# A change to a kernel

A Trainium2 kernel in raw Bass. Each change is traced through the code before it is run; then its result is given, and at the end why.

## The inputs

From the reference program:

~~~python
kernel_name = 'mk_macaron_d2_jaxref_r8_7416b0'
~~~

The reference program's inputs, by name, type and shape:

~~~text
L0_attn_x: float32 [4, 1024, 128]
L0_attn_Wq: float32 [128, 128]
L0_attn_bq: float32 [128]
L0_attn_Wk: float32 [128, 128]
L0_attn_bk: float32 [128]
L0_attn_Wv: float32 [128, 128]
L0_attn_bv: float32 [128]
L0_attn_Wo: float32 [128, 128]
L0_attn_bo: float32 [128]
L0_attn_projection: float32 [16, 32, 8]
L0_ffn_expert_sel: float32 [32, 128]
L0_ffn_keys: float32 [32, 128, 64]
L0_ffn_values: float32 [32, 64, 128]
L1_attn_P_q: float32 [16, 128, 64]
L1_attn_P_k: float32 [16, 128, 64]
L1_attn_P_v: float32 [16, 128, 64]
L1_attn_P_o: float32 [16, 128, 64]
L1_ffn_Wg: float32 [128, 8]
L1_ffn_W1: float32 [8, 128, 512]
L1_ffn_b1: float32 [8, 512]
L1_ffn_W2: float32 [8, 512, 128]
L1_ffn_b2: float32 [8, 128]
~~~

## The kernel

This version passes the check below. Parts that the changes do not touch are left out, as marked.

~~~python
from contextlib import ExitStack
from dataclasses import dataclass
from typing import Callable
import concourse.bass as bass
from concourse import mybir
F32 = mybir.dt.float32
F32R = mybir.dt.float32r
BF16 = mybir.dt.bfloat16
I32 = mybir.dt.int32
U32 = mybir.dt.uint32
ALU = mybir.AluOpType
ACT = mybir.ActivationFunctionType
AX = mybir.AxisListType
P = 128
BATCH, SEQ = 4, 1024
T = BATCH * SEQ
NT = T // P
BT = 4
BLK = BT * P
NB = T // BLK
LN_EPS = 1e-5
E0, F0, TOP0 = 32, 64, 4
NF0 = E0 * F0 // P
H0, HD0, FEAT0 = 16, 8, 32
# ... lines 25 to 41 left out
ROWS = E1 * REGION + BLK
# ... lines 43 to 46 left out
class Stage:
    S: dict
    tensor: Callable
    scalar: Callable
    vector: Callable
# ... lines 52 to 57 stand in the diff
    vector: Callable
def build(nc, I, out):
    top = ExitStack()
# ... lines 61 to 73 stand in the diff
    w32_mem = ExitStack()
# ... lines 75 to 78 left out
    hg = sb("hg", [P, 2, BLK], F32)
# ... lines 80 to 84 left out
    HID = 5
    hidden = raw_flat[:, 0:HID * BLK].rearrange("p (s n) -> p s n", n=BLK)
# ... lines 87 to 90 left out
    later = sb("later", [P, T], F32, later_mem)
# ... lines 92 to 94 left out
    ident = sb("ident", [P, P], F32)
    before = sb("before", [P, P], BF16)
# ... lines 97 to 100 left out
    sel32 = sb("sel32", [P, E0], F32)
# ... lines 102 to 105 left out
    kept_nb, kept_rs = sb("kept_nb", [P, NT], F32), sb("kept_rs", [P, NT], F32)
# ... lines 107 to 119 left out
    xn = ed[:, 0]
    oT = ed[:, 1].rearrange("p t d -> p (t d)")
    psum = top.enter_context(nc.psum_tensor("psum", [P, 8, BLK], F32))
    def bank(k):
        return psum[:, k, :]
    def tiles(k):
        return psum[:, k, :].rearrange("p (t d) -> p t d", t=BT)
    def blk(i, n=BLK):
        return bass.ds(i * n, n)
    def spread_gates(pe, dst, i):
        for t in range(BT):
            one = gate[:, bass.ds(i * BT + t, 1), :].rearrange("p a e -> p (a e)")
            for c in range(P // E0):
                last = pe.matmul(dst[c * E0:(c + 1) * E0, t * P:(t + 1) * P], one, ident[:], start=True, stop=True)
        return last
    x_in = I["L0_attn_x"].rearrange("b s d -> (b s) d").rearrange("(t p) d -> p t d", p=P)
    out_v = out.rearrange("b s d -> (b s) d").rearrange("(t p) d -> p t d", p=P)
    spare_v, spare_p = sb("spare_v", [P, 1], F32), sb("spare_p", [P, 1], F32)
# ... lines 138 to 140 left out
    def ln_step(e, i, k, step, xn_ready, nt=BT):
        xn = ed[:].rearrange("p k t d -> p (k t) d")
# ... lines 143 to 188 left out
        for _ in range(3):
# ... lines 190 to 208 left out
    def split_pe(pe, S, beside=None):
# ... lines 210 to 223 left out
    wo0 = sb("wo0", [P, P], F32, scope)
# ... lines 225 to 251 left out
    k_sum, k_root, rn = (sb(n, [P, BT * H0], F32, scope) for n in ("k_sum", "k_root", "rn"))
    q_norm, q_den, q_num = sb("q_norm", [P, 2, BLK], F32, scope), sb("q_den", [P, BLK], F32, scope), sb("q_num", [P, BLK], F32, scope)
# ... lines 254 to 259 left out
    f_dnh, f_dnl, f_dn = wreg[:, 2, :], wreg[:, 3, :], w32[:, 2, :]
    NV = H1 * DK
    q_h, q_l, k_h, k_l = (wreg[:, 2 + k // 2, (k % 2) * NV:(k % 2 + 1) * NV] for k in range(4))
    v_h, v_l = (wreg[:, 0, k * NV:(k + 1) * NV] for k in range(2))
    o_dn = w32[:, 1, 0:NV]
    def dealt(w):
        return w.rearrange("p (j k e) -> p j k e", j=NF0, e=E0)
    def setup():
        XL = 4
        x_load, w_load, p_load = [sem(f"x_load{k}") for k in range(XL)], sem("w_load"), sem("p_load")
# ... lines 270 to 275 left out
        S = {n: sem("op_" + n) for n in names}
# ... lines 277 to 279 left out
        B_X, B_L, B_P, B_M, B_W, B_V = (0, 1), (2, 3), 4, 5, 6, 7
        HALF = NB // 2
        gtok, left = choice_rooms()
        xT = later[:]
        weights = ((dealt(f_uph), dealt(f_upl), rawU[:].rearrange("p e (j k) -> p j k e", j=NF0)),
                   (f_dnh.rearrange("p (j d) -> p j d", j=NF0), f_dnl.rearrange("p (j d) -> p j d", j=NF0), rawD[:]),
                   (w0[:, 0], w0[:, 1], rawA[:]))
# ... lines 287 to 429 left out
            def normalise(i):
                act.wait_ge(S["set"], i // HALF + 1)
                wait_past(act, S["xT_done"], i - 1)
                for t in range(BT):
                    at = i * BT + t
                    last = act.activation(ed[:, i % 2, t, :], x[:, at, :], ACT.Identity, bias=kept_nb[:, at:at + 1],
                                          scale=kept_rs[:, at:at + 1])
                last.then_inc(S["xn_ready"], 1)
# ... lines 438 to 441 left out
            def squash(i):
                act.wait_ge(S["logit_done"], i + 1)
                wait_past(act, S["gate_set"], i - ROOMS + 1)
                act.activation(gtok[i % ROOMS][:, :, 0:E0], bank(B_L[i % 2])[:, 0:P].rearrange("p (t e) -> p t e", t=BT), ACT.Sigmoid
                               ).then_inc(S["gate_in"], 1)
# ... lines 447 to 492 left out
        def choose(dve, k, parts=(0, 1, 2)):
            if 0 in parts:
                dve.wait_ge(S["gate_in"], k + 1)
            choose_gates(dve, k, S, gtok[k % ROOMS], left, parts)
        def late_dve(dve, i, j):
            if CHOSEN + i < NB and j in (6, 8, 10):
                choose(dve, CHOSEN + i, (j // 2 - 3,))
# ... lines 500 to 533 left out
    GW = E0 + 8 - TOP0
    ROOMS, CHOSEN = 3, 5
    FILL = -1.0
    def product3(pe, dst, wh, wl, i, start=True, stop=True):
# ... lines 538 to 540 left out
    def wait_past(e, semaphore, count):
        if not isinstance(count, int) or count > 0:
            e.wait_ge(semaphore, count)
    def choice_rooms():
        some = row[:].rearrange("p s c w -> p (s c w)")
        rooms = [some[:, a * BT * GW:(a + 1) * BT * GW].rearrange("p (t e) -> p t e", t=BT) for a in range(ROOMS + 1)]
        return rooms[:ROOMS], rooms[ROOMS]
    def choose_gates(dve, k, S, gtok, left, parts=(0, 1, 2)):
# ... lines 549 to 563 left out
            dve.tensor_tensor(gate[:, blk(k, BT), :], gtok[:, :, 0:E0], left[:, :, 0:E0], ALU.subtract).then_inc(S["gate_set"], 1)
# ... lines 565 to 573 left out
    RAW_AT = 2 * P
# ... lines 575 to 605 left out
        raw = found[:, RAW_AT:RAW_AT + BT * E1].rearrange("p (t e) -> p t e", t=BT)
# ... lines 607 to 657 left out
        at = i * BT + t
        last = act.activation(row_of(i)[:, t, :, 0:P], x[:, at:at + 1, :].to_broadcast([P, 2, P]), ACT.Identity,
                              bias=kept_nb[:, at:at + 1], scale=kept_rs[:, at:at + 1])
# ... lines 661 to 777 left out
        act.activation(raw_q, raw_q, ACT.Copy, scale=-LOGIT_SCALE).then_inc(H["q_scaled"], 1)
# ... lines 779 to 797 left out
    MOE_AT = 7
# ... lines 799 to 817 left out
    def gated(ph, ahead, choose_late, nf, up, dn, scale):
        names = ["up_done", "g_done", "g_copied", "hg_done", "hi_done", "lo_dve", "lo_pool", "dn_done", "oT_ready",
                 "back_done", "added", "xn_ready", "xT_done", "xh_done", "xl_done", "step", "blanked"]
        S = {n: sem(f"{ph}_{n}") for n in names}
        B_UP, B_G, B_OUT, B_BACK, B_XT = (0, 1, 3), 2, (4, 7), 5, 6
# ... lines 823 to 850 left out
        def next_xT(pe, i):
            pe.wait_ge(S["xn_ready"], i + 1)
            wait_past(pe, S["xl_done"], i)
            for t in range(BT):
                last = pe.transpose(tiles(B_XT)[:, t, :], xn[:, t, :], ident[:])
            last.then_inc(S["xT_done"], 1)
        def next_high(act, i):
            act.wait_ge(S["xT_done"], i + 1)
            act.activation(xh[:, blk(i)], bank(B_XT), ACT.Copy).then_inc(S["xh_done"], 1)
        def add_residual(dve, i):
            dve.wait_ge(S["back_done"], i + 1)
            xb = x[:, blk(i, BT), :]
            dve.tensor_tensor(xb, xb, tiles(B_BACK), ALU.add).then_inc(S["added"], 1)
        def normalise(dve, i, k):
            if k == 0:
                dve.wait_ge(S["added"], i + 1)
            if k == LN_STEPS - 1 and i > 0:
                dve.wait_ge(S["xT_done"], i)
            ln_step(dve, i, k, S["step"], S["xn_ready"])
        def next_low(dve, i):
            dve.wait_ge(S["xh_done"], i + 1)
            dve.tensor_tensor(xl[:, blk(i)], bank(B_XT), xh[:, blk(i)].bitcast(F32),
                              ALU.subtract).then_inc(S["xl_done"], 1)
        def late_pe(pe):
            next_xT(pe, NB - 1)
        def late_act(act):
            next_high(act, NB - 1)
        def late_dve(dve, n):
            if n == 0:
                add_residual(dve, NB - 1)
            elif n <= LN_STEPS:
                normalise(dve, NB - 1, n - 1)
            elif n == LN_STEPS + 1:
                next_low(dve, NB - 1)
# ... lines 885 to 937 left out
        def scalar(act):
            def copy_gates(i):
                act.wait_ge(S["g_done"], i + 1)
                wait_past(act, S["hg_done"], (i - 1) * nf)
                act.activation(r[:, i % 2, :], bank(B_G), ACT.Copy).then_inc(S["g_copied"], 1)
# ... lines 943 to 1002 left out
        def gpsimd(pool):
            def low(i, j, first):
# ... lines 1005 to 1008 left out
                pool.tensor_tensor(hl[:, j % SLOTS, :], kept[n % len(kept)], hh[:, j % SLOTS, :].bitcast(F32),
                                   ALU.subtract).then_inc(S["lo_pool"], 1)
# ... lines 1011 to 1015 left out
        def sync(sp):
# ... lines 1017 to 1023 stand in the diff
        if first:
# ... lines 1025 to 1030 stand in the diff
        gtok, left = (r[:, a, 0:BT * GW].rearrange("p (t e) -> p t e", t=BT) for a in range(2))
        B_UP, B_G, B_OUT, B_TURN, B_R = (0, 1, 2), 3, (4, 7), 5, 6
# ... lines 1033 to 1053 left out
        def col(w, j):
# ... lines 1055 to 1060 stand in the diff
                last.then_inc(S["routed"], 1)
            def gates_of(i):
                wait_past(pe, S["g_copied"], i)
                if first:
                    pe.wait_ge(S["gate_set"], i + 1)
                else:
                    pe.wait_ge(ahead["p_kept"], i // (NB // BATCH) + 1)
                spread_gates(pe, bank(B_G), i).then_inc(S["g_done"], 1)
# ... lines 1069 to 1080 stand in the diff
                pe.wait_ge(S["oT_ready"], k + 1)
                wait_past(pe, S["xT_copied"], k)
                if first:
                    pe.wait_ge(S["gate_in"], min(k + 2, NB))
# ... lines 1085 to 1087 left out
            def turn_x(k):
                pe.wait_ge(S["added"], k + 1)
# ... lines 1090 to 1100 left out
            def count(k):
                pe.wait_ge(S["pick_step"], COUNT_AT * (k + 1))
                chosen = m16[:, :, blk(k, BT)].rearrange("p (c e) t -> p e c t", c=2)
                w = 2 * E1 * BT
# ... lines 1105 to 1119 stand in the diff
                    if first and j == ROUTE and i < NB - 1:
                        route(i + 1)
# ... lines 1122 to 1134 left out
            pe.wait_ge(S["g_copied"], NB)
            count_all(pe, S)
        def scalar(act):
# ... lines 1138 to 1144 stand in the diff
                act.activation(oT, bank(B_OUT[k % 2]), ACT.Copy, scale=scale).then_inc(S["oT_ready"], 1)
            def copy_xT(k):
                act.wait_ge(S["xT_done"], k + 1)
                wait_past(act, S["logit_done"], k)
                act.activation(xT, bank(B_TURN), ACT.Copy).then_inc(S["xT_copied"], 1)
            def squash(i):
                act.wait_ge(S["routed"], i + 1)
# ... lines 1152 to 1164 stand in the diff
                        squash(i + 1)
                    for k in blocks_at(i, j, COPY):
                        copy_xT(k)
                    for k in blocks_at(i, j, ROOT):
                        deviation(act, k, S)
# ... lines 1170 to 1176 left out
            if first:
                act.wait_ge(M["split"], E1)
                act.wait_ge(S["gate_set"], NB)
# ... lines 1180 to 1184 left out
        def vector(dve):
            def apply_gates(i, j):
                n = i * nf + j
                dve.wait_ge(S["up_done"], n + 1)
# ... lines 1189 to 1195 stand in the diff
                    last = dve.tensor_tensor(out, raw, gates_now, ALU.mult)
                last.then_inc(S["hid_done"], 1)
            def add_residual(k):
                dve.wait_ge(S["back_done"], k + 1)
                xb = x[:, blk(k, BT), :]
                dve.tensor_tensor(xb, xb, tiles(B_TURN), ALU.add).then_inc(S["added"], 1)
# ... lines 1202 to 1204 left out
            def choose(i, parts=(0, 1, 2)):
                if 0 in parts:
                    dve.wait_ge(S["gate_in"], i + 1)
                    wait_past(dve, S["step"], NORMS * (i - 1))
                choose_gates(dve, i, S, gtok, left, parts)
# ... lines 1210 to 1216 stand in the diff
                        apply_gates(i, j)
                    if i == 0 and closing:
                        closing.vector(dve, j)
# ... lines 1220 to 1237 left out
            dve.tensor_tensor(L, L, kept_rs[:].unsqueeze(2).to_broadcast([P, NT, E1]), ALU.mult).then_inc(S["logits_scaled"], 1)
            positions(dve, S)
        def gpsimd(pool):
            def paced(k, m):
                return min(nf * (k + 1) + PLACE + 2 + m * nf // 8, NB * nf)
            if first:
                moe_low(pool, M, 0)
            else:
                pool.wait_ge(ahead["blanked"], 16 * (ROWS // BLK))
            for k in range(NB):
# ... lines 1248 to 1253 stand in the diff
        def sync(sp):
            if first:
                moe_load(sp, M)
                sp.wait_ge(S["dn_done"], NB * nf)
                heads_load(sp, H, S)
        S["heads"] = H
        return Stage(S, tensor, scalar, vector, gpsimd, sync)
    UNROLL = SEQ // BLK
    KVN = P + 1 + HPC
    NORMS = 8
    def measure_step(dve, k, n, S):
# ... lines 1265 to 1294 left out
    def deviation(act, k, S):
        act.wait_ge(S["step"], NORMS * k + 2)
        act.activation(rs[:], mv[:, :, 1], ACT.Sqrt, bias=ln_eps[:]).then_inc(S["root"], 1)
# ... lines 1298 to 1303 left out
    def linear_kv(ahead, late):
        names = ("kv_done", "f_done", "biased", "squared", "reduced", "rooted", "n_set", "inv", "spread", "scaled", "f_ready", "cleared",
                 "sums_done", "fin_step", "y_ready", "turned", "kept", "summed", "ks_read", "w_load")
        S = {n: sem(f"a0_{n}") for n in names}
        B_F, B_KV, B_X, B_T = (0, 1, 2), (3, 4), (5, 6), 7
# ... lines 1309 to 1315 left out
        STEPS = NB + UNROLL + 2
# ... lines 1317 to 1385 left out
        def sync(sp):
            sp.wait_ge(ahead["dn_done"], NB * NF0)
            values = I["L0_ffn_values"].rearrange("e (j k) d -> k e j d", j=NF0)
            for k in range(P // E0):
                sp.dma_start(f_dn.rearrange("p (j d) -> p j d", j=NF0)[k * E0:(k + 1) * E0], values[k]
                             ).then_inc(S["w_load"], 16)
            sp.wait_ge(S["w_load"], 16 * (P // E0))
# ... lines 1393 to 1425 left out
            dve.tensor_scalar(kv_flat[:, b, :], bank(B_T)[:, 2 * P:2 * P + 2], YAT_EPS, None, ALU.mult).then_inc(S["ks_read"], 1)
        def end_pe(pe, i):
# ... lines 1428 to 1432 left out
        def end_dve(dve, i):
# ... lines 1434 to 1438 left out
        def vector(dve):
            def bias(i, a):
# ... lines 1441 to 1486 left out
            for i in range(NB + 2):
# ... lines 1488 to 1520 left out
                for b in batch_at(i, KEEP):
                    if b < BATCH - 1:
                        keep(dve, b)
                for b in batch_at(i, SPREAD):
                    if b < BATCH - 2:
                        spread_dve(dve, b)
# ... lines 1527 to 1541 stand in the diff
                product3(pe, bank(B_Q), w0[:, 0, 0], w0[:, 1, 0], i).then_inc(S["q_done"], 1)
# ... lines 1543 to 1550 left out
            def attend(i, k):
                if k == 0:
                    pe.wait_ge(S["relu_done"], NCH * (i + 1))
                    wait_past(pe, S["num_set"], i)
# ... lines 1555 to 1560 left out
                last.then_inc(S["den_done" if k else "num_done"], 1)
# ... lines 1562 to 1611 stand in the diff
                wait_past(act, S["nn_done"], i)
                act.activation(q_sq, bank(B_Q), ACT.Square, bias=bcol[:, 0:1]).then_inc(S["squared"], 1)
            def root(i):
                act.wait_ge(S["nn_done"], i + 1)
                wait_past(act, S["n_set"], i)
                act.activation(q_raw, bank(B_Q), ACT.Sqrt).then_inc(S["rooted"], 1)
            def features(i, c):
                n = i * NCH + c
                act.wait_ge(S["s_done"], n + 1)
# ... lines 1621 to 1664 stand in the diff
                dve.wait_ge(S["num_done"], i + 1)
                wait_past(dve, S["o_ready"], i)
                dve.scalar_tensor_tensor(q_num[:], q_norm[:, i % 2, :], kv_flat[:, i // UNROLL, 0:1], bank(B_NUM), ALU.mult, ALU.add
                                         ).then_inc(S["num_set"], 1)
            def denominator(i):
                dve.wait_ge(S["den_done"], i + 1)
                wait_past(dve, S["d_turned"], i)
                dve.scalar_tensor_tensor(q_den[:], q_norm[:, i % 2, :], kv_flat[:, i // UNROLL, 1:2], bank(B_DEN), ALU.mult, ALU.add
                                         ).then_inc(S["den_step"], 1)
# ... lines 1674 to 1718 stand in the diff
        S = {n: sem(f"{ph}_{n}") for n in names}
        for n in ("x_load", "to_load", "y_sent"):
            S[n] = [sem(f"{ph}_{n}{a}") for a in range(2)]
        return S
    def moe_experts(S, before):
# ... lines 1724 to 1726 left out
        xb = xl[:, 0:4 * BLK].rearrange("p (a k n) -> p a k n", a=2, k=2)
        x_in = row[:].rearrange("p s c w -> p (s c w)")[:, 0:2 * BLK].rearrange("p (a t d) -> p a t d", a=2, t=BT)
        y_row = ed
        gates = gate[:].rearrange("p t e -> p (t e)")
        hid = [r[:, 0, :], r[:, 1, :], gates[:, 0:BLK], gates[:, BLK:]]
        yT = hg[:, 0, :]
        B_UP, B_OUT, B_BACK, B_XT = (0, 1, 2, 3), (4, 7), 5, 6
# ... lines 1734 to 1752 left out
        def sync(sp):
            def rows_from(sp, b):
                first = sp.value_load(row_at[0:1, bass.ds(b.n + 1, 1)], min_val=0, max_val=ROWS - BLK)
                return rows[bass.ds(first, BLK), :].rearrange("(t p) w -> p t w", p=P)
            def one(b):
# ... lines 1758 to 1771 left out
        def tensor(pe):
# ... lines 1773 to 1779 left out
            def up(b, j):
# ... lines 1781 to 1786 left out
                dst, cols = bank(B_UP[j]), slice(j * P, (j + 1) * P)
# ... lines 1788 to 1791 left out
            def down(b, j):
# ... lines 1793 to 1797 left out
                dst, cols = bank(B_OUT[b.odd]), slice(j * P, (j + 1) * P)
# ... lines 1799 to 1809 left out
            def one(b):
# ... lines 1811 to 1844 left out
            def next_high(b):
                act.wait_ge(S["xt_done"], b.n + 1)
                if b.past(2):
                    act.wait_ge(S["up_done"], (b.n - 1) * Q)
                act.activation(xb[:, b.odd, 0], bank(B_XT), ACT.Copy).then_inc(S["xh_done"], 1)
# ... lines 1850 to 1891 left out
            def next_low(b):
                dve.wait_ge(S["xh_done"], b.n + 1)
                dve.tensor_tensor(xb[:, b.odd, 1], bank(B_XT), xb[:, b.odd, 0].bitcast(F32), ALU.subtract
                                  ).then_inc(S["xl_done"], 1)
# ... lines 1896 to 1952 left out
    def moe_combine(before, S, beside=None):
        final = beside is None
        B_XT = (4, 5, 6, 7)
# ... lines 1956 to 1963 left out
        def sync(sp):
            for a in range(2):
                sp.wait_ge(before["y_sent"][a], 16 * BT * ((SPARSE + 1 - a) // 2))
            for i in range(NB):
                wait_past(sp, S["added"], i - AHEAD + 1)
                sp.dma_start(slots[:, 0, i % AHEAD], answers_v[:, 0, blk(i, BT), :]).then_inc(y_in[i % AHEAD], 16)
                sp.dma_start(slots[:, 1, i % AHEAD], answers_v[:, 1, blk(i, BT), :]).then_inc(y_in[i % AHEAD], 16)
# ... lines 1971 to 1984 left out
            def normalise(i):
                for t in range(BT):
                    at = i * BT + t
                    last = act.activation(normal[:, at, :], x[:, at, :], ACT.Identity, bias=v_all[:, at:at + 1],
                                          scale=y_all[:, at:at + 1])
                last.then_inc(S["xn_act"], 1)
# ... lines 1991 to 2049 left out
            def normalise(i):
                for t in range(BT):
                    at = i * BT + t
                    last = dve.tensor_scalar(normal[:, at, :], x[:, at, :], aggr[:, at, 0:1], y_all[:, at:at + 1],
                                             ALU.subtract, ALU.mult)
                last.then_inc(S["xn_dve"], 1)
# ... lines 2056 to 2067 left out
        def gpsimd(pool):
            for i in range(0 if final else NB):
                pool.wait_ge(S["summed"], i + 1)
                xb = x[:, blk(i, BT), :]
                pool.tensor_tensor(xb, xb, slots[:, 0, i % AHEAD], ALU.add).then_inc(S["added"], 1)
# ... lines 2073 to 2082 left out
    def softmax_diagonal(split, used):
        names = ("projected", "out_act", "out_dve", "k_hi", "k_lo", "q_hi", "q_lo", "multiplied", "scored", "mx_done", "diag_in",
                 "exp_done", "own_turned", "arg_set", "all_exp", "inverted", "p_set", "p_kept", "blanked")
        S = {n: sem(f"a1_{n}") for n in names}
# ... lines 2087 to 2169 left out
        def sync(sp):
            blank_rows(sp, S["blanked"])
# ... lines 2172 to 2279 left out
        def end_pe(pe, j):
# ... lines 2281 to 2286 left out
        def end_dve(dve, j):
# ... lines 2288 to 2351 left out
        opening = Beside(open_pe, open_act, open_dve)
        closing = Beside(end_pe, end_act, end_dve)
        return Stage(S, tensor, scalar, vector, gpsimd, sync), opening, closing
    whole = sb("whole", [P, E1], I32)
# ... lines 2356 to 2397 stand in the diff
        split["y_in"] = [sem(f"m0c_y_in{a}") for a in range(4)]
# ... lines 2399 to 2409 stand in the diff
        combine_2 = moe_combine(experts_2.S, last)
# ... lines 2411 to 2416 stand in the diff
                softmax.sync(sp)
                sort_2.sync(sp)
                experts_2.sync(sp)
# ... lines 2420 to 2425 stand in the diff
                softmax.tensor(pe)
                sort_2.tensor(pe)
                experts_2.tensor(pe)
# ... lines 2429 to 2434 stand in the diff
                softmax.scalar(act)
                sort_2.scalar(act)
                experts_2.scalar(act)
# ... lines 2438 to 2443 stand in the diff
                softmax.vector(dve)
                sort_2.vector(dve)
                experts_2.vector(dve)
# ... lines 2447 to 2452 stand in the diff
                softmax.gpsimd(pool)
# ... lines 2454 to 2462 stand in the diff
        'L1_attn_P_k', 'L1_attn_P_v', 'L1_attn_P_o', 'L1_ffn_Wg', 'L1_ffn_W1', 'L1_ffn_b1', 'L1_ffn_W2', 'L1_ffn_b2']
_OUTS = [((BATCH, SEQ, P), 'float32')]
# ... lines 2465 to 2480 left out
~~~

## The check

Each version is built for the chip and then run in the instruction-level simulator with its race detector on. The run must end, and the outputs must be finite and agree with the reference within bounds. A version can fail by a data race, a semaphore race, a deadlock, NaN or inf, wrong values, a read of memory that it has not written, or a refusal by the build. The simulator fills memory that was never written with NaN and refuses most reads of bytes that still belong to an earlier tile.

## Change 1, to the kernel above

~~~diff
--- before.py
+++ after.py
@@ -52,6 +52,14 @@
     gpsimd: Callable
     sync: Callable
 @dataclass
+class Gates:
+    S: dict
+    route: Callable
+    squash: Callable
+    choose: Callable
+    spread: Callable
+    copy: Callable
+@dataclass
 class Beside:
     tensor: Callable
     scalar: Callable
@@ -61,13 +69,12 @@
     def sb(name, shape, dt, stack=top):
         return stack.enter_context(nc.sbuf_tensor(name, shape, dt))
     held = []
+    free = []
     def sem(name):
+        if free:
+            return free.pop()
         held.append(nc.alloc_semaphore(name))
         return held[-1]
-    def end_phase():
-        nc.clear_and_free_semaphores(list(held))
-        nc.all_engine_barrier()
-        held.clear()
     x = sb("x", [P, NT, P], F32)
     xh = sb("xh", [P, T], F32R)
     xl = sb("xl", [P, T], F32R)
@@ -1017,7 +1024,7 @@
             sp.wait_ge(ahead["consts"], 2)
             blank_rows(sp, S["blanked"])
         return Stage(S, tensor, scalar, vector, gpsimd, sync), Beside(late_pe, late_act, late_dve)
-    def sorted_ffn(ph, nf, up, dn, relu, scale, first=False, ahead=None, closing=None):
+    def sort_sems(ph, first):
         names = ("up_done", "g_done", "g_copied", "hid_done", "dn_done", "oT_ready", "back_done", "added", "step", "root", "scaled",
                  "xT_done", "xT_copied", "logit_done", "r_init", "pick_step", "place_step", "counted", "filled", "tagged", "spaced", "all_counted",
                  "end_step", "logits_scaled", "pos_step", "listed", "sorted", "exp_done")
@@ -1025,6 +1032,29 @@
             names += ("routed", "gate_in", "cleared", "max_done", "top_set", "rest_set", "gate_set")
         S = {n: sem(f"{ph}_{n}") for n in names}
         S["sent"] = [sem(f"{ph}_sent{a}") for a in range(2)]
+        return S
+    def first_gates(S):
+        rooms, left = choice_rooms()
+        gtok = rooms[0]
+        def route(pe, dst):
+            for t in range(BT):
+                last = pe.matmul(dst[:, t * E0:(t + 1) * E0], later[:, blk(t, P)], sel32[:], start=True, stop=True)
+            last.then_inc(S["routed"], 1)
+        def squash(act, src):
+            act.wait_ge(S["routed"], 1)
+            act.activation(gtok[:, :, 0:E0], src[:, 0:P].rearrange("p (t e) -> p t e", t=BT), ACT.Sigmoid).then_inc(S["gate_in"], 1)
+        def choose(dve, parts):
+            if 0 in parts:
+                dve.wait_ge(S["gate_in"], 1)
+            choose_gates(dve, 0, S, gtok, left, parts)
+        def spread(pe, dst):
+            pe.wait_ge(S["gate_set"], 1)
+            spread_gates(pe, dst, 0).then_inc(S["g_done"], 1)
+        def copy(act, src):
+            act.wait_ge(S["g_done"], 1)
+            act.activation(hg[:, 1, :], src, ACT.Copy).then_inc(S["g_copied"], 1)
+        return Gates(S, route, squash, choose, spread, copy)
+    def sorted_ffn(S, nf, up, dn, relu, scale, first=False, ahead=None, closing=None, weights=None, used=()):
         H, M = (heads_sems(), moe_sems()) if first else (None, None)
         ROUTE, SQUASH, CHOICE = 9, 10, (11, 12, 13)
         GATES_AT = nf - 2 if first else nf - 3
@@ -1055,6 +1085,7 @@
             return w[:, j * P:(j + 1) * P]
         def tensor(pe):
             def route(i):
+                pe.wait_ge(ahead["xl_done"], i + 1)
                 wait_past(pe, S["xT_copied"], i - 1)
                 for t in range(BT):
                     last = pe.matmul(bank(B_TURN)[:, t * E0:(t + 1) * E0], later[:, blk(i * BT + t, P)], sel32[:], start=True, stop=True)
@@ -1069,12 +1100,16 @@
             def up_product(i, j):
                 n = i * nf + j
                 wait_past(pe, S["hid_done"], n - len(B_UP) + 1)
+                if first and j == 0:
+                    pe.wait_ge(ahead["xl_done"], i + 1)
                 product3(pe, bank(B_UP[n % len(B_UP)]), col(up[0], j), col(up[1], j), i).then_inc(S["up_done"], 1)
             def down_product(i, j):
                 n = i * nf + j
                 if j == 0:
                     wait_past(pe, S["oT_ready"], i - 1)
                 pe.wait_ge(S["hid_done"], n + 1)
+                if first and n == 0:
+                    pe.wait_ge(weights, 16 * (P // E0))
                 pe.matmul(bank(B_OUT[i % 2]), col(dn, j), hidden[:, n % HID, :], start=(j == 0), stop=(j == nf - 1)
                           ).then_inc(S["dn_done"], 1)
             def back(k):
@@ -1105,15 +1140,13 @@
                 for a, m in enumerate((before, onesb)):
                     last = pe.matmul(bank(B_R)[:, a * w:(a + 1) * w], m[:], chosen, start=True, stop=True)
                 last.then_inc(S["counted"], 1)
-            if first:
-                route(0)
             for i in range(PERIODS):
                 for j in range(nf):
                     if i < NB:
                         up_product(i, j)
                     if i == 0 and closing:
                         closing.tensor(pe, j)
-                    if i == 0 and j == 2:
+                    if not first and i == 0 and j == 2:
                         gates_of(0)
                     for k, m in behind(i, j):
                         down_product(k, m)
@@ -1138,7 +1171,7 @@
             def copy_gates(i):
                 act.wait_ge(S["g_done"], i + 1)
                 wait_past(act, S["hid_done"], (i - 1) * nf)
-                act.activation(hg[:, i % 2, :], bank(B_G), ACT.Copy).then_inc(S["g_copied"], 1)
+                act.activation(hg[:, 1 - i % 2, :], bank(B_G), ACT.Copy).then_inc(S["g_copied"], 1)
             def evacuate(k):
                 act.wait_ge(S["dn_done"], nf * (k + 1))
                 wait_past(act, S["back_done"], k)
@@ -1152,13 +1185,14 @@
                 wait_past(act, S["gate_set"], i)
                 act.activation(gtok[:, :, 0:E0], bank(B_TURN)[:, 0:P].rearrange("p (t e) -> p t e", t=BT), ACT.Sigmoid
                                ).then_inc(S["gate_in"], 1)
-            if first:
-                squash(0)
-            copy_gates(0)
+            if not first:
+                copy_gates(0)
             for i in range(PERIODS):
                 for j in range(nf):
                     if i == 0 and closing:
                         closing.scalar(act, j)
+                    if first and j == MOE_AT and i == 0:
+                        act.wait_ge(ahead["added"], NB)
                     if first and j == MOE_AT and i < E1:
                         moe_high(act, M, i)
                     if first and j == SQUASH and i < NB - 1:
@@ -1189,7 +1223,7 @@
                 if j == 0:
                     dve.wait_ge(S["g_copied"], i + 1)
                 wait_past(dve, S["dn_done"], n - HID + 1)
-                raw, gates_now, out = bank(B_UP[n % len(B_UP)]), hg[:, i % 2, :], hidden[:, n % HID, :]
+                raw, gates_now, out = bank(B_UP[n % len(B_UP)]), hg[:, 1 - i % 2, :], hidden[:, n % HID, :]
                 if relu:
                     last = dve.scalar_tensor_tensor(out, raw, 0.0, gates_now, ALU.max, ALU.mult)
                 else:
@@ -1210,7 +1244,6 @@
             if first:
                 dve.memset(gtok[:, :, E0:], FILL).then_inc(S["cleared"], 1)
                 dve.wait_ge(S["cleared"], 1)
-                choose(0)
             for i in range(PERIODS):
                 for j in range(nf):
                     if i < NB:
@@ -1248,6 +1281,9 @@
                 if first and k + 1 < E1:
                     moe_low(pool, M, k + 1)
                 send_rows(pool, k, S, paced)
+                if k == 0:
+                    for one in used:
+                        pool.sem_clear(one)
             if first:
                 pool.wait_ge(S["spaced"], NB)
                 apart(pool, spare_p).then_inc(S["spaced"], 1)
@@ -1527,15 +1563,34 @@
         return Stage(S, tensor, scalar, vector, gpsimd, sync), end_pe, end_dve
     feat_q = [raw_flat[:, a * NCH * BLK:(a + 1) * NCH * BLK].rearrange("p (c n) -> p c n", c=NCH) for a in range(2)]
     q_sq, r_wide, o_cols, q_raw = r[:, 0, :], r[:, 1, :], hg[:, 0, :], hg[:, 1, :]
-    def linear_q(ahead, end_pe, end_dve):
+    def linear_q(ahead, end_pe, end_dve, gates):
         names = ("q_done", "squared", "nn_done", "rooted", "n_set", "s_done", "relu_done", "num_done", "den_done", "num_set", "den_step",
                  "den_set", "d_turned", "inv", "wide", "w_turned", "o_ready", "y_done", "added", "step", "root", "scaled", "xn_ready",
-                 "xT_done", "xT_out")
+                 "xT_done", "xT_out", "xl_done")
         S = {n: sem(f"a0q_{n}") for n in names}
         B_Q, B_S, B_NUM, B_DEN, B_T, B_XT, B_Y = 0, (1, 2), 3, 4, 5, 6, 7
-        STEPS = NB + 4
+        OWN_STEPS, ROUTE_AT, CHOOSE_AT, SPREAD_AT = NB + 1, NB - 2, NB - 1, NB
         def there(i):
             return 0 <= i < NB
+        def turn_wide(pe, i):
+            pe.wait_ge(S["wide"], i + 1)
+            for t in range(BT):
+                last = pe.transpose(tiles(B_T)[:, t, :], r_wide[:, t * P:(t + 1) * P], ident[:])
+            last.then_inc(S["w_turned"], 1)
+        def project(pe, i):
+            pe.wait_ge(S["o_ready"], i + 1)
+            wait_past(pe, S["added"], i)
+            if i == 0:
+                pe.wait_ge(ahead["ks_read"], BATCH)
+            for t in range(BT):
+                last = pe.matmul(tiles(B_Y)[:, t, :], o_cols[:, t * P:(t + 1) * P], wo0[:], start=True, stop=True)
+            last.then_inc(S["y_done"], 1)
+        def next_xT(pe, i):
+            pe.wait_ge(S["xn_ready"], BT * (i + 1))
+            wait_past(pe, S["xT_out"], i)
+            for t in range(BT):
+                last = pe.transpose(tiles(B_XT)[:, t, :], xn[:, t, :], ident[:])
+            last.then_inc(S["xT_done"], 1)
         def tensor(pe):
             def query(i):
                 wait_past(pe, S["rooted"], i)
@@ -1562,50 +1617,65 @@
             def turn_den(i):
                 pe.wait_ge(S["den_set"], i + 1)
                 wait_past(pe, S["o_ready"], i)
+                if i + 1 == ROUTE_AT:
+                    pe.wait_ge(gates.S["gate_in"], 1)
+                if i + 1 == SPREAD_AT:
+                    pe.wait_ge(gates.S["g_copied"], 1)
                 for t in range(BT):
                     last = pe.transpose(tiles(B_T)[:, t, :], q_den[:, t * P:(t + 1) * P], ident[:])
                 last.then_inc(S["d_turned"], 1)
-            def turn_wide(i):
-                pe.wait_ge(S["wide"], i + 1)
-                for t in range(BT):
-                    last = pe.transpose(tiles(B_T)[:, t, :], r_wide[:, t * P:(t + 1) * P], ident[:])
-                last.then_inc(S["w_turned"], 1)
-            def project(i):
-                pe.wait_ge(S["o_ready"], i + 1)
-                wait_past(pe, S["added"], i)
-                if i == 0:
-                    pe.wait_ge(ahead["ks_read"], BATCH)
-                for t in range(BT):
-                    last = pe.matmul(tiles(B_Y)[:, t, :], o_cols[:, t * P:(t + 1) * P], wo0[:], start=True, stop=True)
-                last.then_inc(S["y_done"], 1)
-            def next_xT(i):
-                pe.wait_ge(S["xn_ready"], BT * (i + 1))
-                wait_past(pe, S["xT_out"], i)
-                for t in range(BT):
-                    last = pe.transpose(tiles(B_XT)[:, t, :], xn[:, t, :], ident[:])
-                last.then_inc(S["xT_done"], 1)
-            for i in range(STEPS):
+            for i in range(OWN_STEPS):
                 if there(i):
                     query(i)
                     features(i, 0)
                 end_pe(pe, i)
                 if there(i - 2):
-                    turn_wide(i - 2)
+                    turn_wide(pe, i - 2)
                 if there(i):
                     features(i, 1)
                     norms(i)
                     features(i, 2)
                 if there(i - 2):
-                    project(i - 2)
+                    project(pe, i - 2)
+                if i == ROUTE_AT:
+                    pe.wait_ge(S["xl_done"], 1)
+                    gates.route(pe, bank(B_T))
+                if i == SPREAD_AT:
+                    gates.spread(pe, bank(B_T))
                 if there(i - 1):
                     attend(i - 1, 0)
                     attend(i - 1, 1)
                 if there(i):
                     features(i, 3)
                 if there(i - 3):
-                    next_xT(i - 3)
+                    next_xT(pe, i - 3)
                 if there(i - 1):
                     turn_den(i - 1)
+        def late_pe(pe, j):
+            if j == 1:
+                turn_wide(pe, NB - 1)
+            if j == 3:
+                project(pe, NB - 1)
+            if j == 5:
+                next_xT(pe, NB - 2)
+            if j == 10:
+                next_xT(pe, NB - 1)
+        def widen(act, i):
+            act.wait_ge(S["inv"], i + 1)
+            wait_past(act, S["w_turned"], i)
+            act.activation(r_wide.rearrange("p (g d) -> p g d", d=HD0), rn[:].unsqueeze(2).to_broadcast([P, BT * H0, HD0]),
+                           ACT.Copy).then_inc(S["wide"], 1)
+        def normalise(act, i):
+            act.wait_ge(S["scaled"], i + 1)
+            wait_past(act, S["xT_done"], i)
+            for t in range(BT):
+                at = i * BT + t
+                act.activation(xn[:, t, :], x[:, at, :], ACT.Identity, bias=kept_nb[:, at:at + 1],
+                               scale=kept_rs[:, at:at + 1]).then_inc(S["xn_ready"], 1)
+        def next_high(act, i):
+            act.wait_ge(S["xT_done"], i + 1)
+            act.activation(xh[:, blk(i)], bank(B_XT), ACT.Copy)
+            act.activation(later[:, blk(i)], bank(B_XT), ACT.Copy).then_inc(S["xT_out"], 1)
         def scalar(act):
             def square(i):
                 act.wait_ge(S["q_done"], i + 1)
@@ -1621,44 +1691,65 @@
                 wait_past(act, S["den_done"], i - 1)
                 act.activation(feat_q[i % 2][:, c, :], bank(B_S[n % len(B_S)]), ACT.Relu, bias=bp_cols[:, c:c + 1]
                                ).then_inc(S["relu_done"], 1)
-            def widen(i):
-                act.wait_ge(S["inv"], i + 1)
-                wait_past(act, S["w_turned"], i)
-                act.activation(r_wide.rearrange("p (g d) -> p g d", d=HD0), rn[:].unsqueeze(2).to_broadcast([P, BT * H0, HD0]),
-                               ACT.Copy).then_inc(S["wide"], 1)
-            def normalise(i):
-                act.wait_ge(S["scaled"], i + 1)
-                wait_past(act, S["xT_done"], i)
-                for t in range(BT):
-                    at = i * BT + t
-                    act.activation(xn[:, t, :], x[:, at, :], ACT.Identity, bias=kept_nb[:, at:at + 1],
-                                   scale=kept_rs[:, at:at + 1]).then_inc(S["xn_ready"], 1)
-            def next_high(i):
-                act.wait_ge(S["xT_done"], i + 1)
-                act.activation(xh[:, blk(i)], bank(B_XT), ACT.Copy)
-                act.activation(later[:, blk(i)], bank(B_XT), ACT.Copy).then_inc(S["xT_out"], 1)
-            for i in range(STEPS):
+            for i in range(OWN_STEPS):
                 if there(i - 2):
-                    widen(i - 2)
+                    widen(act, i - 2)
                 if there(i):
                     square(i)
                     features(i, 0)
                     features(i, 1)
                 if there(i - 4):
-                    next_high(i - 4)
+                    next_high(act, i - 4)
                 if there(i):
                     root(i)
                     features(i, 2)
+                if i == ROUTE_AT:
+                    gates.squash(act, bank(B_T))
+                if i == SPREAD_AT:
+                    act.wait_ge(S["n_set"], NB)
+                    gates.copy(act, bank(B_T))
                 if there(i - 3):
                     deviation(act, i - 3, S)
-                    normalise(i - 3)
+                    normalise(act, i - 3)
                 if there(i):
                     features(i, 3)
+        def late_act(act, j):
+            if j == 0:
+                widen(act, NB - 1)
+            if j == 1:
+                next_high(act, NB - 3)
+            if j == 2:
+                deviation(act, NB - 2, S)
+            if j == 4:
+                normalise(act, NB - 2)
+            if j == 6:
+                next_high(act, NB - 2)
+                deviation(act, NB - 1, S)
+            if j == 9:
+                normalise(act, NB - 1)
+            if j == 11:
+                next_high(act, NB - 1)
         def gpsimd(pool):
             for i in range(NB):
                 pool.wait_ge(S["rooted"], i + 1)
                 wait_past(pool, S["den_set"], i - 1)
                 pool.tensor_scalar(q_norm[:, i % 2, :], q_raw, NORM_EPS, None, ALU.add).then_inc(S["n_set"], 1)
+        def inverse(dve, i):
+            dve.wait_ge(S["d_turned"], i + 1)
+            wait_past(dve, S["wide"], i)
+            dve.reciprocal(rn[:], bank(B_T).rearrange("p (g d) -> p g d", d=HD0)[:, :, 0]).then_inc(S["inv"], 1)
+        def quotient(dve, i):
+            dve.wait_ge(S["num_set"], i + 1)
+            dve.wait_ge(S["w_turned"], i + 1)
+            wait_past(dve, S["y_done"], i)
+            dve.tensor_tensor(o_cols, q_num[:], bank(B_T), ALU.mult).then_inc(S["o_ready"], 1)
+        def add_residual(dve, i):
+            dve.wait_ge(S["y_done"], i + 1)
+            xb = x[:, blk(i, BT), :]
+            dve.tensor_tensor(xb, xb, tiles(B_Y), ALU.add).then_inc(S["added"], 1)
+        def next_low(dve, i):
+            dve.wait_ge(S["xT_out"], i + 1)
+            dve.tensor_tensor(xl[:, blk(i)], later[:, blk(i)], xh[:, blk(i)].bitcast(F32), ALU.subtract).then_inc(S["xl_done"], 1)
         def vector(dve):
             def numerator(i):
                 dve.wait_ge(S["n_set"], i + 1)
@@ -1674,45 +1765,66 @@
                 dve.wait_ge(S["den_step"], 2 * i + 1)
                 dve.scalar_tensor_tensor(q_den[:], q_norm[:, i % 2, :], DEN_MIN, q_den[:], ALU.mult, ALU.max).then_inc(S["den_set"], 1)
                 apart(dve, spare_v).then_inc(S["den_step"], 1)
-            def inverse(i):
-                dve.wait_ge(S["d_turned"], i + 1)
-                wait_past(dve, S["wide"], i)
-                dve.reciprocal(rn[:], bank(B_T).rearrange("p (g d) -> p g d", d=HD0)[:, :, 0]).then_inc(S["inv"], 1)
-            def quotient(i):
-                dve.wait_ge(S["num_set"], i + 1)
-                dve.wait_ge(S["w_turned"], i + 1)
-                wait_past(dve, S["y_done"], i)
-                dve.tensor_tensor(o_cols, q_num[:], bank(B_T), ALU.mult).then_inc(S["o_ready"], 1)
-            def add_residual(i):
-                dve.wait_ge(S["y_done"], i + 1)
-                xb = x[:, blk(i, BT), :]
-                dve.tensor_tensor(xb, xb, tiles(B_Y), ALU.add).then_inc(S["added"], 1)
-            def next_low(i):
-                dve.wait_ge(S["xT_out"], i + 1)
-                dve.tensor_tensor(xl[:, blk(i)], later[:, blk(i)], xh[:, blk(i)].bitcast(F32), ALU.subtract)
-            for i in range(STEPS):
+            for i in range(OWN_STEPS):
                 end_dve(dve, i)
                 if there(i - 2):
-                    inverse(i - 2)
+                    inverse(dve, i - 2)
                 if there(i - 3):
-                    add_residual(i - 3)
+                    add_residual(dve, i - 3)
                     for k in range(2):
                         measure_step(dve, i - 3, k, S)
+                if i == CHOOSE_AT:
+                    gates.choose(dve, (0,))
                 if there(i - 2):
-                    quotient(i - 2)
+                    quotient(dve, i - 2)
                 if there(i - 3):
                     measure_step(dve, i - 3, 2, S)
+                if i == CHOOSE_AT:
+                    gates.choose(dve, (1,))
                 if there(i - 4):
-                    next_low(i - 4)
+                    next_low(dve, i - 4)
                 if there(i - 3):
                     for k in range(3, NORMS):
                         measure_step(dve, i - 3, k, S)
+                if i == CHOOSE_AT:
+                    gates.choose(dve, (2,))
                 if there(i - 1):
                     numerator(i - 1)
                     denominator(i - 1)
+        def late_dve(dve, j):
+            if j == 0:
+                inverse(dve, NB - 1)
+                add_residual(dve, NB - 2)
+                for k in range(2):
+                    measure_step(dve, NB - 2, k, S)
+            if j == 2:
+                quotient(dve, NB - 1)
+                measure_step(dve, NB - 2, 2, S)
+                next_low(dve, NB - 3)
+            if j == 3:
+                for k in range(3, 6):
+                    measure_step(dve, NB - 2, k, S)
+            if j == 4:
+                for k in range(6, NORMS):
+                    measure_step(dve, NB - 2, k, S)
+            if j == 5:
+                add_residual(dve, NB - 1)
+                for k in range(2):
+                    measure_step(dve, NB - 1, k, S)
+            if j == 6:
+                measure_step(dve, NB - 1, 2, S)
+            if j == 7:
+                next_low(dve, NB - 2)
+                for k in range(3, 5):
+                    measure_step(dve, NB - 1, k, S)
+            if j == 8:
+                for k in range(5, NORMS):
+                    measure_step(dve, NB - 1, k, S)
+            if j == 12:
+                next_low(dve, NB - 1)
         def sync(sp):
             pass
-        return Stage(S, tensor, scalar, vector, gpsimd, sync)
+        return Stage(S, tensor, scalar, vector, gpsimd, sync), Beside(late_pe, late_act, late_dve)
     def experts_sems(ph):
         names = ("up_done", "act_done", "hi_done", "lo_done", "dn_done", "xt_done", "xh_done", "xl_done", "w_up", "w_dn",
                  "b1_set", "b2_set", "oT_ready", "back_done", "y_out", "spaced", "weight_step", "weighted")
@@ -2356,42 +2468,17 @@
     iota8 = sb("iota8", [P, E1], F32)
     ffn = dict(nf=NF0, up=(f_uph, f_upl), scale=0.5)
     heads = dict(nf=NF2, up=(v_h, v_l), scale=1.0)
-    def first_half():
+    def program():
         opening, choose_late = setup()
         ffn_1, late = gated("f0", opening.S, choose_late, dn=(f_dnh, f_dnl), **ffn)
         keys, end_pe, end_dve = linear_kv(ffn_1.S, late)
-        queries = linear_q(keys.S, end_pe, end_dve)
-        with nc.Block() as block:
-            @block.sync
-            def _(sp):
-                opening.sync(sp)
-                ffn_1.sync(sp)
-                keys.sync(sp)
-            @block.gpsimd
-            def _(pool):
-                opening.gpsimd(pool)
-                ffn_1.gpsimd(pool)
-                keys.gpsimd(pool)
-                queries.gpsimd(pool)
-            @block.tensor
-            def _(pe):
-                opening.tensor(pe)
-                ffn_1.tensor(pe)
-                keys.tensor(pe)
-                queries.tensor(pe)
-            @block.scalar
-            def _(act):
-                opening.scalar(act)
-                ffn_1.scalar(act)
-                keys.scalar(act)
-                queries.scalar(act)
-            @block.vector
-            def _(dve):
-                opening.vector(dve)
-                ffn_1.vector(dve)
-                keys.vector(dve)
-                queries.vector(dve)
-    def second_half():
+        over = list(held)
+        sort_S = sort_sems("f1", True)
+        began = len(held)
+        queries, q_late = linear_q(keys.S, end_pe, end_dve, first_gates(sort_S))
+        over += held[began:]
+        sort = sorted_ffn(sort_S, dn=f_dn, relu=True, first=True, ahead=queries.S, closing=q_late, weights=keys.S["w_load"], used=over, **ffn)
+        free.extend(over)
         names = ("scaled", "summed", "added", "step", "measured", "gathered", "root", "shifted", "xn_act", "xn_dve", "xT_done", "xh_done",
                  "xl_done")
         split = {n: sem("m0c_" + n) for n in names}
@@ -2399,11 +2486,10 @@
         E = experts_sems("m0e")
         used = [one for n, k in E.items() if n != "y_sent" for one in (k if isinstance(k, list) else [k])] + split["y_in"]
         E2 = dict(E, y_sent=[sem(f"m1e_y_sent{a}") for a in range(2)])
-        sort = sorted_ffn("f1", dn=f_dn, relu=True, first=True, **ffn)
         experts_of = moe_experts(E, sort.S)
-        softmax, opening, closing = softmax_diagonal(split, used)
-        combine = moe_combine(experts_of.S, split, opening)
-        sort_2 = sorted_ffn("a1o", dn=o_dn, relu=False, ahead=softmax.S, closing=closing, **heads)
+        softmax, unit_first, closing = softmax_diagonal(split, used)
+        combine = moe_combine(experts_of.S, split, unit_first)
+        sort_2 = sorted_ffn(sort_sems("a1o", False), dn=o_dn, relu=False, ahead=softmax.S, closing=closing, **heads)
         experts_2 = moe_experts(E2, sort_2.S)
         last = {n: sem("m1c_" + n) for n in ("summed", "added", "stored")}
         last["y_in"] = split["y_in"]
@@ -2411,6 +2497,10 @@
         with nc.Block() as block:
             @block.sync
             def _(sp):
+                opening.sync(sp)
+                ffn_1.sync(sp)
+                keys.sync(sp)
+                queries.sync(sp)
                 sort.sync(sp)
                 experts_of.sync(sp)
                 combine.sync(sp)
@@ -2420,6 +2510,10 @@
                 combine_2.sync(sp)
             @block.tensor
             def _(pe):
+                opening.tensor(pe)
+                ffn_1.tensor(pe)
+                keys.tensor(pe)
+                queries.tensor(pe)
                 sort.tensor(pe)
                 experts_of.tensor(pe)
                 combine.tensor(pe)
@@ -2429,6 +2523,10 @@
                 combine_2.tensor(pe)
             @block.scalar
             def _(act):
+                opening.scalar(act)
+                ffn_1.scalar(act)
+                keys.scalar(act)
+                queries.scalar(act)
                 sort.scalar(act)
                 experts_of.scalar(act)
                 combine.scalar(act)
@@ -2438,6 +2536,10 @@
                 combine_2.scalar(act)
             @block.vector
             def _(dve):
+                opening.vector(dve)
+                ffn_1.vector(dve)
+                keys.vector(dve)
+                queries.vector(dve)
                 sort.vector(dve)
                 experts_of.vector(dve)
                 combine.vector(dve)
@@ -2447,6 +2549,10 @@
                 combine_2.vector(dve)
             @block.gpsimd
             def _(pool):
+                opening.gpsimd(pool)
+                ffn_1.gpsimd(pool)
+                keys.gpsimd(pool)
+                queries.gpsimd(pool)
                 sort.gpsimd(pool)
                 experts_of.gpsimd(pool)
                 combine.gpsimd(pool)
@@ -2454,9 +2560,7 @@
                 sort_2.gpsimd(pool)
                 experts_2.gpsimd(pool)
                 combine_2.gpsimd(pool)
-    first_half()
-    end_phase()
-    second_half()
+    program()
     top.close()
 _INS = ['L0_attn_x', 'L0_attn_Wq', 'L0_attn_bq', 'L0_attn_Wk', 'L0_attn_bk', 'L0_attn_Wv', 'L0_attn_bv', 'L0_attn_Wo',
         'L0_attn_bo', 'L0_attn_projection', 'L0_ffn_expert_sel', 'L0_ffn_keys', 'L0_ffn_values', 'L1_attn_P_q',
~~~

### Trace

1. The diff, in order.
- `Gates` dataclass added.
- `sem()` now pops from `free`; `end_phase` (clear, free, all-engine barrier) is removed.
- `sort_sems` is split out. `first_gates` adds route/squash/choose/spread/copy for block 0, touching `later`, `gtok` in `row`, `hg[:, 1]`, and a bank passed in.
- `sorted_ffn`: PE waits on `ahead["xl_done"]` in `route` and in `up_product` at j == 0, and waits on `weights` at n == 0. The gate parity of `hg` flips to `1 - i % 2`. Block 0's own route, squash, copy and choose go. ACT waits for `ahead["added"]`. Pool clears every semaphore in `used` when k == 0.
- `linear_q`: gains `xl_done`, runs NB + 1 steps, and moves its tail into late_pe/late_act/late_dve. Block 0's gates use bank 5 (`B_T`) at steps 6 and 8.
- The two halves become one `program()`. `over` collects old semaphores, is passed as `used`, and is put in `free`.

2. Constants: T = 4096, BLK = 512, NB = 8, NF0 = 32·64/128 = 16. Hence nf = 16 in the first sort, and n = 16i + j.

3. Block 0 gates on bank 5. Route runs at PE step 6, after `turn_wide(4)` and `project(4)`. `project(4)` waits `o_ready` 5, so quotient(4) has read the bank. Route's own read of `later` waits `xl_done` 1. The next writer is turn_den(5), where i + 1 == 6 makes it wait `gate_in` 1, which follows squash's read. Spread at step 8 follows `project(6)`, which waits `o_ready` 7. Then turn_den(7) waits `g_copied` 1. Closed by these two waits.

4. Does gates.copy overwrite `hg[:, 1]`, which is `q_raw`, while it is needed? Pool reads `q_raw` for block 7 and increments `n_set` to 8; ACT executes `act.wait_ge(S["n_set"], NB)` before the copy. Closed. The flipped parity puts block 0's gates in `hg[:, 1]` and leaves `hg[:, 0]`, which is `o_cols`, for late project(7). Block 1's copy waits `g_done` 2, which PE posts after closing j == 3. That too is ordered, since `gates_of(1)` sits at GATES_AT = 14.

5. The tail against the first sort. up_product(0, 0) needs `xh` and `xl` of block 0: `xl_done` ≥ 1. At that point linear_q has run steps 0..8 and DVE's next_low covered i − 4 = 0..4, so `xl_done` is 5 without any late work. late_dve j == 2 gives 6, j == 7 gives 7, j == 12 gives 8. Block 5's product needs 6, and so on. Could period 0 block itself? late_pe j == 5 transposes block 6 after ACT's normalise at j == 4, and DVE's scale steps are at j 3 and 4. PE j == 10 needs normalise(7) at ACT j == 9, after DVE j == 8. PE runs at most three products ahead, but its wait at 10 needs only DVE j ≤ 8, which needs products up to 8. No cycle here.

6. Gate choice 0: GATES' squash waits `routed` 1 and DVE waits `gate_in` 1. The sort's route(1) is the second increment, and squash(1) waits `routed` 2. Counts agree. The FILL memset of columns 32 up follows the first choice and touches its own gtok in `r`.

7. Which semaphores are in `over`? `over = list(held)` is taken after setup, gated and linear_kv. Then sort_S is allocated, `began = len(held)`, and linear_q allocates its names. `over += held[began:]` therefore adds every linear_q semaphore, including the new `xl_done`. `free` is still empty, so they are all fresh entries in `held`.

8. When are they cleared? Pool in `sorted_ffn`: for k == 0, after `send_rows(pool, k, S, paced)`, `for one in used: pool.sem_clear(one)`. The pacing is `min(nf * (k + 1) + PLACE + 2 + m * nf // 8, NB * nf)`. For k = 0 this is 18 + PLACE + 2m; with m up to 7 it is 32 + PLACE out of 128. send_rows and PLACE are left out, but this pace belongs to block 0's rows, and the loop has seven more blocks after it. The clear thus lands around period 2.

9. Who still waits on them then? `ahead=queries.S`, and PE executes, for each i in 0..7:
`if first and j == 0: pe.wait_ge(ahead["xl_done"], i + 1)`
and `route(i + 1)` at j == 9 of period i executes `pe.wait_ge(ahead["xl_done"], i + 1)` with its own argument, i.e. up to 8. The last increment of `xl_done` is next_low(7) at late_dve j == 12 in period 0, giving 8. Nothing raises it afterwards under that name.

10. Hand run. Period 0: waits 1 and 2, value 5 rising to 8. Period 1: waits 2 and 3, value 8. Around period 2 Pool clears: value 0. Period 3: up_product(3, 0) at n = 48 waits for 4; period 7's waits for 8. With the value at 0 PE stops.

11. Can the Pool clear be held off until PE's last wait? PE's last such wait is at n = 112. Pool at k == 0 is paced near n = 32 + PLACE, and nothing printed links it to n = 112. If Pool does lag, some PE waits pass, but the clear is then unordered with them, which is a semaphore race. Either way it is a fault.

12. Could a reuse of the popped semaphore refill it? `free.extend(over)` hands it to split, experts or later stages. Their instructions sit behind the first sort on each engine. The sort's ACT and DVE wait on `dn_done` and `up_done` of later periods from PE, so they never reach them. The stop is permanent.

13. The other carried waits: `weights` at n == 0 and `ahead["added"]` at ACT i == 0, j == 7 both precede the clear. ACT reaches moe_high(1) at period 1, and Pool's moe_low(1) is behind it. Those two are ordered. The ordering of gated's `blanked` increments lies in lines left out.

14. Weighing: gates and bank sharing close. The fault is `xl_done` cleared at k == 0 while PE still has waits up to 8 on it. The race detector may object first to a PE wait passed just beside the clear, for example route(3) at n = 41. That depends on timing, whereas the starved wait follows from the pacing itself. Forecast: PE hangs on `xl_done` in a middle period, with a semaphore race as the second candidate.

Verdict before the run: it deadlocks (chance of passing: 7 in 100).

### Result

The version failed with a data race.

~~~text
RaceCondition: Single-core race (core 0)
READ(spare_v) without proper synchronization with prior op WRITE(spare_v) which is DVE instruction #806, but this READ is only synchronized with DVE instructions through #805.
Prior Instruction I-13703 : DVE TensorTensor wait:S[a0q_step]>=33 out=[dt.float32@spare_v_set:[[1, 128], [1, 1]]] in=[dt.float32@spare_v_set:[[1, 128], [1, 1]], dt.float32@spare_v_set:[[1, 128], [1, 1]]] op=AluOpType.mult 
Current Instruction I-13709 : DVE TensorTensor wait:S[f1_gate_in]>=1 out=[dt.float32@spare_v_set:[[1, 128], [1, 1]]] in=[dt.float32@spare_v_set:[[1, 128], [1, 1]], dt.float32@spare_v_set:[[1, 128], [1, 1]]] op=AluOpType.mult 
~~~

## Trying a fix

The read of `spare_v` that waits for `f1_gate_in` >= 1 belongs to `gates.choose(dve, (0,))`. The prior write, DVE #806, waits for `a0q_step` >= 33 = NORMS * 4 + 1, so it is block 4's `measure_step` with k = 1, directly before. `gate_in` follows only an older chain, and the new `choose` waits for no `step`, unlike the sort's. The change's interleaving of the choice set this off. One repair is a step wait and no norm step between the parts; choosing after step 7, at count 40, gives both. The sort's `choose(1)` has the same slip: `wait_past` waits for nothing there, while the late norm steps precede it. Separately, step 9's `xl_done` waits outlive the clear; all must precede it.

~~~diff
--- before.py
+++ after.py
@@ -1086,5 +1086,6 @@
         def tensor(pe):
             def route(i):
-                pe.wait_ge(ahead["xl_done"], i + 1)
+                if i == 1:
+                    pe.wait_ge(ahead["xl_done"], i + 1)
                 wait_past(pe, S["xT_copied"], i - 1)
                 for t in range(BT):
@@ -1101,6 +1102,6 @@
                 n = i * nf + j
                 wait_past(pe, S["hid_done"], n - len(B_UP) + 1)
-                if first and j == 0:
-                    pe.wait_ge(ahead["xl_done"], i + 1)
+                if first and j == 0 and i < 2:
+                    pe.wait_ge(ahead["xl_done"], NB if i else 1)
                 product3(pe, bank(B_UP[n % len(B_UP)]), col(up[0], j), col(up[1], j), i).then_inc(S["up_done"], 1)
             def down_product(i, j):
@@ -1241,4 +1242,6 @@
                     dve.wait_ge(S["gate_in"], i + 1)
                     wait_past(dve, S["step"], NORMS * (i - 1))
+                    if i == 1:
+                        dve.wait_ge(ahead["step"], NORMS * NB)
                 choose_gates(dve, i, S, gtok, left, parts)
             if first:
@@ -1774,12 +1777,8 @@
                     for k in range(2):
                         measure_step(dve, i - 3, k, S)
-                if i == CHOOSE_AT:
-                    gates.choose(dve, (0,))
                 if there(i - 2):
                     quotient(dve, i - 2)
                 if there(i - 3):
                     measure_step(dve, i - 3, 2, S)
-                if i == CHOOSE_AT:
-                    gates.choose(dve, (1,))
                 if there(i - 4):
                     next_low(dve, i - 4)
@@ -1788,5 +1787,6 @@
                         measure_step(dve, i - 3, k, S)
                 if i == CHOOSE_AT:
-                    gates.choose(dve, (2,))
+                    dve.wait_ge(S["step"], NORMS * (i - 2))
+                    gates.choose(dve, (0, 1, 2))
                 if there(i - 1):
                     numerator(i - 1)
~~~

Count 40 covers all of block 4's norm steps, and the next printed user of `spare_v`, `denominator(6)`, waits for an increment issued after the choice. Count 64 is reached at j == 8, before `choose(1)`. PE's last `xl_done` wait moves to n = 16, where `hid_done` 14 already implies `next_low(7)` was issued; the clear is paced at 18 + PLACE or later. The removed barrier may hide further races in left-out lines, such as DMA loads or the gate rooms in `row`. Chance of passing: 45 in 100.

The patched version passed the check.

The run confirms the patch as a whole; the patched version was not run on a chip. It cures the race, and gives up spreading block 0's choice among the norm steps. That no norm step may stand "between the parts" is not shown: a `step` wait before each part was not tried. The wait for 64 before the sort's choice 1 and the `xl_done` hunks had no run alone. That the sort's `choose(1)` "has the same slip" is not shown either. By then DVE has waited for `up_done` 12, which PE raises after `next_xT(NB - 1)` and so after `scaled` 8; whether that already covers the last norm write of `spare_v` depends on `measure_step`, which is left out. That the clear comes after PE's wait at n = 16 rests on `send_rows`, also left out, and on the run that passed.

## Why change 1 failed

The rule comes from the message: a DVE read needs proper synchronization even behind a DVE write. The Trainium skill's VectorE page agrees that the DRAIN does not make a same-engine read-after-write safe. In the kernel before the change, choice 0 stood behind `nc.all_engine_barrier()`, with no norm step of the attention beside it.

On a chip the multiply only feeds that scratch column back to itself, so likely only the checker objects.

The trace in hindsight. Step 6 left out the deciding check, though its counts are right. It checked the new choice with "GATES' squash waits `routed` 1 and DVE waits `gate_in` 1" and closed on counts, without looking at the choice's DVE neighbours. `denominator` shows `apart(dve, spare_v).then_inc(S["den_step"], 1)`, so `spare_v` is visibly a shared DVE scratch column that such step chains use.

Steps 7 to 11 describe a separate fault that the failing run never reached: `pool.sem_clear(one)` on `xl_done` while PE still waits on it up to 8. The patched version does not have it. `route` waits only at i == 1, and `up_product` takes its last wait, for NB, at n = 16. Whether it would show as a hang or as a semaphore race was not run.

Step 14's "gates and bank sharing close" carried the omission of step 6 forward. Its forecast of a hang, and the verdict of a deadlock, were wrong: the DVE pair lies in step 7 of `linear_q`, before the first sort begins.

To carry over. When a chain of DVE operations is spliced between steps of another chain, check every scratch operand both share, and look for a wait that is ordered after the other chain's last write of it, on whatever semaphore, since DVE program order does not cover a read after a write.
